# A change to a kernel

A Trainium2 kernel in raw Bass. Each change is traced through the code before it is run; then its result is given, and at the end why.

## The inputs

From the reference program:

~~~python
kernel_name = 'mk_dlrm_tower_d1_rec_r8_109c0c'
~~~

The reference program's inputs, by name, type and shape:

~~~text
dense_ctx: float32 [512, 16]
ids: int32 [512, 32]
tbl_0: float32 [125000, 64]
tbl_1: float32 [1250, 64]
tbl_2: float32 [1250, 64]
tbl_3: float32 [1000, 64]
tbl_4: float32 [1250, 64]
tbl_5: float32 [1000, 64]
tbl_6: float32 [125000, 64]
tbl_7: float32 [1000, 64]
tbl_8: float32 [125000, 64]
tbl_9: float32 [1000, 64]
tbl_10: float32 [1000, 64]
tbl_11: float32 [1000, 64]
tbl_12: float32 [1250, 64]
tbl_13: float32 [1250, 64]
tbl_14: float32 [1250, 64]
tbl_15: float32 [1250, 64]
tbl_16: float32 [12500, 64]
tbl_17: float32 [12500, 64]
tbl_18: float32 [1000, 64]
tbl_19: float32 [1000, 64]
tbl_20: float32 [1250, 64]
tbl_21: float32 [1250, 64]
tbl_22: float32 [12500, 64]
tbl_23: float32 [12500, 64]
tbl_24: float32 [1250, 64]
tbl_25: float32 [12500, 64]
tbl_26: float32 [1250, 64]
tbl_27: float32 [1000, 64]
tbl_28: float32 [1250, 64]
tbl_29: float32 [1000, 64]
tbl_30: float32 [1000, 64]
tbl_31: float32 [1000, 64]
W_top1: float32 [208, 512]
b_top1: float32 [512]
W_top2: float32 [512, 256]
b_top2: float32 [256]
W_top3: float32 [256, 1]
L0_rec_W1: float32 [128, 1024]
L0_rec_b1: float32 [128]
L0_rec_W2: float32 [128, 2048]
L0_rec_b2: float32 [128]
~~~

## The kernel

This version passes the check below.

~~~python
from contextlib import ExitStack
import concourse.bass as bass
from concourse import mybir
ALU = mybir.AluOpType
ACT = mybir.ActivationFunctionType
F32 = mybir.dt.float32
F32R = mybir.dt.float32r
I32 = mybir.dt.int32
P = 128
BANK = 512
B, F, D = 512, 32, 64
NC = 2
N = NC * BANK
UB = N // D
U = B // UB
Q = P // F
NG = UB // Q
T1 = 4
A_ARR, B_ARR = 2, F // Q
HG = 64 // A_ARR
T2 = A_ARR * B_ARR
HSTEP = Q
FAR = "far"
MULT1 = (0, 1, 2, FAR, 3)
PAIRS2 = T2 // 2
RING = 8
SPLIT = ((2, 3), (5,), (10, 11), (12, 13))
RESTS = (2, 3, 6, 7)
GRING = 2
WHOLE = tuple(q for q in range(T2) if not any(q in group for group in SPLIT))
ORDER2 = WHOLE + tuple(q for group in SPLIT for q in group)
NW = len(WHOLE)
PLACE = {q: n for n, q in enumerate(ORDER2)}
BS = 2
GBS = 4
XF = F // 2
XC = P // (NC * XF)
XK = XC * XF
CTX = 16
N1, N2 = 512, 256
HEAD_LOADS = 6
HEAD_PARTS = (slice(0, B - 2 * UB), slice(B - 2 * UB, B))
def build(nc, ids, offs, table, w1a, w1b, w1x, minus, b1, w2, b2, wt1z1, wt1z2, bt1, wt2, bt2, wt3, ctxT, out):
    rows = nc.dram_tensor("rows", (U, 2 * F, N), F32, kind="Internal").ap()
    def field_rows(unit, first, step):
        return bass.AP(rows.tensor, (unit * 2 * F + first) * N, [[N, F], [step * N, Q], [1, N]])
    def side_src(unit, side, c):
        return bass.AP(rows.tensor, (unit * 2 * F + side * XF) * N + c * BANK, [[N, XF], [0, XC], [1, BANK]])
    def store_dst(unit, copy):
        return bass.AP(rows.tensor, (unit * 2 + copy) * F * N, [[NG * D, P], [1, NG * D]])
    ctx = ExitStack()
    with ctx:
        def sb(name, shape, dt=F32):
            return ctx.enter_context(nc.sbuf_tensor(name, shape, dt))
        def pb(name, shape):
            return ctx.enter_context(nc.psum_tensor(name, shape, F32))
        def sem(name):
            return ctx.enter_context(nc.semaphore(name))
        ids_sb = sb("ids_sb", [P, U * NG], I32)
        offs_sb = sb("offs_sb", [P, 1], I32)
        idx = sb("idx", [P, U * NG], I32)
        gathered = sb("gathered", [P, GBS, NG * D])
        same = sb("same", [P, N])
        roll = sb("roll", [P, BS, B_ARR, N])
        x_sides = sb("x_sides", [P, 2, BANK])
        xa = sb("xa", [P, A_ARR, N])
        x1 = sb("x1", [P, N])
        feat1 = sb("feat1", [P, T1, N])
        feat2 = sb("feat2", [P, RING, N])
        feat_x = sb("feat_x", [P, BANK])
        part_x = sb("part_x", [P, BANK], F32R)
        split_x = sb("split_x", [P, BANK], F32R)
        part = sb("part", [P, GRING, 2, N], F32R)
        rest = sb("rest", [P, GRING, 2, N], F32R)
        w1_sb = sb("w1_sb", [P, T1, P])
        w1b_sb = sb("w1b_sb", [P, T1, P])
        w1x_sb = sb("w1x_sb", [P, 2, P])
        w1x_sum = sb("w1x_sum", [P, P])
        w1x_part = sb("w1x_part", [P, P], F32R)
        w1x_split = sb("w1x_split", [P, P], F32R)
        minus_sb = sb("minus_sb", [P, 2])
        w2_sb = sb("w2_sb", [P, T2, P])
        w2_part = sb("w2_part", [P, T2 - NW, P], F32R)
        w2_rest = sb("w2_rest", [P, T2 - NW, P], F32R)
        b1_sb, b2_sb = sb("b1_sb", [P, 1]), sb("b2_sb", [P, 1])
        bt1_sb = sb("bt1_sb", [P, N1 // P])
        bt2_sb = sb("bt2_sb", [P, N2 // P])
        wt3_sb = sb("wt3_sb", [P, N2 // P])
        z1, z2 = sb("z1", [P, B]), sb("z2", [P, B])
        wt1z1_sb, wt1z2_sb = same[:, 0:N1], same[:, N1:2 * N1]
        wt2_sb = x_sides[:].rearrange("p s (k n) -> p (s k) n", n=N2)
        late = roll[:, U % BS]
        t1 = late[:, 0:2].rearrange("p a (n b) -> p (a n) b", b=B)
        t2 = late[:, 2].rearrange("p (n b) -> p n b", b=B)
        y_sb = x1[0:1, 0:B]
        x1_ps = pb("x1_ps", [P, 2, N])
        x2_ps = pb("x2_ps", [P, 2, N])
        head_ps = x1_ps[:].rearrange("p a (n b) -> p (a n) b", b=B)
        top2_ps = x2_ps[:, U % 2].rearrange("p (n b) -> p n b", b=B)
        y_ps = x2_ps[0:1, (U - 1) % 2, 0:B]
        s_ids, s_idx = sem("s_ids"), sem("s_idx")
        s_gather = [sem(f"s_gather{g}") for g in range(GBS)]
        s_store = [sem(f"s_store{g}") for g in range(GBS)]
        s_store_first = sem("s_store_first")
        s_w1, s_w2, s_bias, s_head, s_ctx = sem("s_w1"), sem("s_w2"), sem("s_bias"), sem("s_head"), sem("s_ctx")
        s_sides = sem("s_sides")
        s_same = sem("s_same")
        s_roll = [[sem(f"s_roll{s}_{j}") for j in range(B_ARR)] for s in range(BS)]
        s_xa = [sem(f"s_xa{i}") for i in range(A_ARR)]
        s_w1_ready, s_w2_part, s_w2_rest = sem("s_w1_ready"), sem("s_w2_part"), sem("s_w2_rest")
        s_pair1, s_far, s_pair2 = sem("s_pair1"), sem("s_far"), sem("s_pair2")
        s_part_x, s_split_x, s_part, s_rest = sem("s_part_x"), sem("s_split_x"), sem("s_part"), sem("s_rest")
        s_mult1, s_mult2 = sem("s_mult1"), sem("s_mult2")
        s_x1, s_x2 = sem("s_x1"), sem("s_x2")
        s_top1, s_t1, s_top2, s_t2 = sem("s_top1"), sem("s_t1"), sem("s_top2"), sem("s_t2")
        s_y_ps, s_y, s_out = sem("s_y_ps"), sem("s_y"), sem("s_out")
        def stores(unit):
            return (unit // GBS + (unit % GBS > 0)) * 32
        def mult1(unit, tile):
            return unit * len(MULT1) + MULT1.index(tile) + 1
        def mult2(unit, q):
            return unit * T2 + q + 1
        def pair2(unit, p):
            return unit * PAIRS2 + p + 1
        def group(unit, k):
            return unit * len(SPLIT) + k + 1
        block = ctx.enter_context(nc.Block())
        @block.gpsimd
        def _(pool):
            def gather(u):
                g = u % GBS
                if u == GBS:
                    pool.wait_ge(s_store_first, 32)
                elif u > GBS:
                    pool.wait_ge(s_store[g], stores(u - GBS))
                for n in range(NG):
                    pool.indirect_dma_start(
                        gathered[:, g, n * D:(n + 1) * D], None, table,
                        bass.IndirectOffsetOnAxis(ap=idx[:, u * NG + n:u * NG + n + 1], axis=0)).then_inc(s_gather[g], 16)
            def store(u):
                g = u % GBS
                pool.wait_ge(s_gather[g], (u // GBS + 1) * (16 * NG))
                for copy in range(2):
                    pool.dma_start(store_dst(u, copy), gathered[:, g]).then_inc(s_store[g], 16)
            pool.wait_ge(s_ids, 32)
            nc.gpsimd.tensor_tensor(idx[:], ids_sb[:], offs_sb[:].to_broadcast([P, U * NG]), ALU.add).then_inc(s_idx, 1)
            pool.wait_ge(s_idx, 1)
            gather(0)
            gather(1)
            for u in range(2, U):
                gather(u)
                store(u - 1)
            store(U - 1)
        @block.sync
        def _(sp):
            def stored(u):
                sp.wait_ge(s_store[u % GBS], stores(u))
            def load_same(u):
                sp.dma_start(same[:], field_rows(u, 0, 0)).then_inc(s_same, 16)
            def load_roll(u, j):
                if u >= BS:
                    sp.wait_ge(s_pair2, pair2(u - BS, (T2 - B_ARR + j) // 2))
                sp.dma_start(roll[:, u % BS, j, :], field_rows(u, Q * j, 1)).then_inc(s_roll[u % BS][j], 16)
            def load_sides(u):
                for side in range(2):
                    for c in range(NC):
                        sp.dma_start(x_sides[c * XK:(c + 1) * XK, side], side_src(u, side, c)).then_inc(s_sides, 16)
            def load_xa(u, i):
                if u >= 1:
                    sp.wait_ge(s_pair2, pair2(u - 1, ((i + 1) * B_ARR - 1) // 2))
                src = x1[i:i + (HG - 1) * HSTEP + 1:HSTEP]
                sp.dma_start(xa[:, i, :], src.unsqueeze(1).to_broadcast([HG, Q, N])).then_inc(s_xa[i], 16)
            def load_layer1(u):
                if u >= 1:
                    sp.wait_ge(s_pair1, u * 2)
                load_same(u)
                load_roll(u, 0)
                load_roll(u, 1)
                if u >= 1:
                    sp.wait_ge(s_far, u)
                load_sides(u)
                load_roll(u, 2)
                load_roll(u, 3)
            def load_layer2(u):
                for j in range(T1, B_ARR):
                    load_roll(u, j)
            sp.dma_start(ids_sb[:], ids).then_inc(s_ids, 16)
            sp.dma_start(offs_sb[:], offs).then_inc(s_ids, 16)
            sp.dma_start(w1_sb[:], w1a).then_inc(s_w1, 16)
            sp.dma_start(w1b_sb[:], w1b).then_inc(s_w1, 16)
            sp.dma_start(w1x_sb[:], w1x).then_inc(s_w1, 16)
            sp.dma_start(minus_sb[:], minus).then_inc(s_w1, 16)
            sp.dma_start(b1_sb[:], b1).then_inc(s_bias, 16)
            sp.dma_start(b2_sb[:], b2).then_inc(s_bias, 16)
            sp.dma_start(w2_sb[:], w2).then_inc(s_w2, 16)
            sp.wait_ge(s_gather[0], 16 * NG)
            for copy in range(2):
                sp.dma_start(store_dst(0, copy), gathered[:, 0]).then_inc(s_store_first, 16)
            sp.wait_ge(s_store_first, 32)
            load_layer1(0)
            stored(1)
            load_layer1(1)
            load_layer2(0)
            sp.wait_ge(s_x1, 1)
            for i in range(A_ARR):
                load_xa(0, i)
            load_layer2(1)
            for dst, src in ((bt1_sb, bt1), (bt2_sb, bt2), (wt3_sb, wt3)):
                sp.dma_start(dst[:], src).then_inc(s_head, 16)
            for t in range(U - 1):
                sp.wait_ge(s_x1, t + 2)
                load_xa(t + 1, 0)
                if t + 2 < U:
                    stored(t + 2)
                    load_layer1(t + 2)
                else:
                    sp.dma_start(z1[0:(CTX - 1) * HSTEP + 1:HSTEP], ctxT).then_inc(s_ctx, 16)
                    for dst, src in ((wt1z1_sb, wt1z1), (wt1z2_sb, wt1z2), (wt2_sb, wt2)):
                        sp.dma_start(dst, src).then_inc(s_head, 16)
                load_xa(t + 1, 1)
                if t + 2 < U:
                    load_layer2(t + 2)
            sp.wait_ge(s_y, 1)
            sp.dma_start(out.rearrange("b o -> o b"), y_sb).then_inc(s_out, 16)
            sp.wait_ge(s_out, 16)
        @block.vector
        def _(dve):
            def split_rows(dst, value, rounded, column):
                return nc.vector.scalar_tensor_tensor(dst, rounded.bitcast(F32), minus_sb[:, column:column + 1],
                                                      value, ALU.mult, ALU.add)
            def rolled(u, j):
                dve.wait_ge(s_roll[u % BS][j], (u // BS + 1) * 16)
            def products1(u, n):
                dve.wait_ge(s_same, (u + 1) * 16)
                for j in (2 * n, 2 * n + 1):
                    rolled(u, j)
                if u >= 1:
                    dve.wait_ge(s_mult1, mult1(u - 1, 2 * n + 1))
                tiles = slice(2 * n, 2 * n + 2)
                nc.vector.tensor_tensor(feat1[:, tiles], same[:].unsqueeze(1).to_broadcast([P, 2, N]),
                                        roll[:, u % BS, tiles], ALU.mult).then_inc(s_pair1, 1)
            def products_far(u):
                dve.wait_ge(s_sides, (u + 1) * (16 * 2 * NC))
                if u >= 1:
                    dve.wait_ge(s_split_x, u)
                nc.vector.tensor_tensor(feat_x[:], x_sides[:, 0], x_sides[:, 1], ALU.mult).then_inc(s_far, 1)
            def split_far(u):
                dve.wait_ge(s_part_x, u + 1)
                if u >= 1:
                    dve.wait_ge(s_mult1, mult1(u - 1, FAR))
                split_rows(split_x[:], feat_x[:], part_x[:], 1).then_inc(s_split_x, 1)
            def layer1(u):
                products1(u, 0)
                products_far(u)
                products1(u, 1)
                split_far(u)
            def form_rest(u, k):
                q, n = SPLIT[k][0], len(SPLIT[k])
                slot = q % RING
                dve.wait_ge(s_part, group(u, k))
                nc.vector.tensor_tensor(rest[:, k % GRING, 0:n, :], feat2[:, slot:slot + n, :],
                                        part[:, k % GRING, 0:n, :].bitcast(F32), ALU.subtract).then_inc(s_rest, 1)
            def layer2(u):
                for p in range(PAIRS2):
                    q = 2 * p
                    i, j = divmod(q, B_ARR)
                    if j == 0:
                        dve.wait_ge(s_xa[i], (u + 1) * 16)
                    if i == 0 and j >= T1:
                        rolled(u, j)
                        rolled(u, j + 1)
                    past = u * T2 + q + 2 - RING
                    if past > 0:
                        dve.wait_ge(s_mult2, past)
                    slot = q % RING
                    nc.vector.tensor_tensor(feat2[:, slot:slot + 2, :], xa[:, i, :].unsqueeze(1).to_broadcast([P, 2, N]),
                                            roll[:, u % BS, j:j + 2, :], ALU.mult).then_inc(s_pair2, 1)
                    for k, after in enumerate(RESTS):
                        if after == p:
                            form_rest(u, k)
            dve.wait_ge(s_w1, 64)
            nc.vector.tensor_tensor(w1_sb[:], w1_sb[:], w1b_sb[:], ALU.add).then_inc(s_w1_ready, 1)
            nc.vector.tensor_tensor(w1x_sum[:], w1x_sb[:, 0], w1x_sb[:, 1], ALU.add).then_inc(s_w1_ready, 1)
            dve.wait_ge(s_w1_ready, 2)
            nc.vector.tensor_copy(w1x_part[:], w1x_sum[:]).then_inc(s_w1_ready, 1)
            dve.wait_ge(s_w1_ready, 3)
            split_rows(w1x_split[:], w1x_sum[:], w1x_part[:], 0).then_inc(s_w1_ready, 1)
            dve.wait_ge(s_w2, 16)
            nc.vector.tensor_copy(w2_part[:], w2_sb[:, NW:]).then_inc(s_w2_part, 1)
            dve.wait_ge(s_w2_part, 1)
            nc.vector.tensor_tensor(w2_rest[:], w2_sb[:, NW:], w2_part[:].bitcast(F32), ALU.subtract).then_inc(s_w2_rest, 1)
            layer1(0)
            for t in range(U):
                if t + 1 < U:
                    layer1(t + 1)
                layer2(t)
            dve.wait_ge(s_y_ps, len(HEAD_PARTS))
            nc.vector.tensor_copy(y_sb, y_ps).then_inc(s_y, 1)
        @block.scalar
        def _(act):
            def round_far(u):
                act.wait_ge(s_far, u + 1)
                if u >= 1:
                    act.wait_ge(s_split_x, u)
                nc.scalar.activation(part_x[:], feat_x[:], ACT.Copy).then_inc(s_part_x, 1)
            def round_part(u, k):
                q, n = SPLIT[k][0], len(SPLIT[k])
                slot = q % RING
                act.wait_ge(s_pair2, pair2(u, q // 2))
                if k >= GRING:
                    act.wait_ge(s_mult2, mult2(u, SPLIT[k - GRING][-1]))
                elif u >= 1:
                    act.wait_ge(s_mult2, mult2(u - 1, SPLIT[k - GRING][-1]))
                nc.scalar.activation(part[:, k % GRING, 0:n, :], feat2[:, slot:slot + n, :], ACT.Copy).then_inc(s_part, 1)
            def drain1(u, samples):
                act.wait_ge(s_mult1, (u + 1) * len(MULT1))
                if u >= 1:
                    for i in range(A_ARR):
                        act.wait_ge(s_xa[i], u * 16)
                for b in samples:
                    cols = slice(b * D, (b + 1) * D)
                    last = nc.scalar.activation(x1[:, cols], x1_ps[:, u % 2, cols], ACT.Relu, bias=b1_sb[:],
                                                accum_out=z1[:, u * UB + b:u * UB + b + 1])
                if UB - 1 in samples:
                    last.then_inc(s_x1, 1)
            def drain2(u, samples):
                act.wait_ge(s_mult2, (u + 1) * T2)
                for b in samples:
                    cols = slice(b * D, (b + 1) * D)
                    last = nc.scalar.activation(x2_ps[:, u % 2, cols], x2_ps[:, u % 2, cols], ACT.Relu, bias=b2_sb[:],
                                                accum_out=z2[:, u * UB + b:u * UB + b + 1])
                if UB - 1 in samples:
                    last.then_inc(s_x2, 1)
            def relu_top1(h):
                cols = HEAD_PARTS[h]
                for n in range(N1 // P):
                    act.wait_ge(s_top1, h * (N1 // P) + n + 1)
                    nc.scalar.activation(t1[:, n, cols], head_ps[:, n, cols], ACT.Relu,
                                         bias=bt1_sb[:, n:n + 1]).then_inc(s_t1, 1)
            def relu_top2(h):
                cols = HEAD_PARTS[h]
                for n in range(N2 // P):
                    act.wait_ge(s_top2, h * (N2 // P) + n + 1)
                    nc.scalar.activation(t2[:, n, cols], top2_ps[:, n, cols], ACT.Relu,
                                         bias=bt2_sb[:, n:n + 1]).then_inc(s_t2, 1)
            first, second = range(UB // 2), range(UB // 2, UB)
            act.wait_ge(s_bias, 32)
            round_far(0)
            drain1(0, range(UB))
            for t in range(U - 1):
                round_far(t + 1)
                if t >= 1:
                    drain2(t - 1, first)
                round_part(t, 0)
                round_part(t, 1)
                if t >= 1:
                    drain2(t - 1, second)
                drain1(t + 1, range(UB))
                round_part(t, 2)
                round_part(t, 3)
            act.wait_ge(s_head, 16 * HEAD_LOADS)
            drain2(U - 2, first)
            round_part(U - 1, 0)
            round_part(U - 1, 1)
            drain2(U - 2, second)
            round_part(U - 1, 2)
            round_part(U - 1, 3)
            relu_top1(0)
            drain2(U - 1, range(UB))
            relu_top2(0)
            relu_top1(1)
            relu_top2(1)
        @block.tensor
        def _(pe):
            def chunks(ps, w, x, start, stop):
                for c in range(NC):
                    last = nc.tensor.matmul(ps[:, c * BANK:(c + 1) * BANK], w, x[:, c * BANK:(c + 1) * BANK],
                                            start=start, stop=stop)
                return last
            def chunks_far(ps, start, stop):
                for c in range(NC):
                    held = slice(c * XK, (c + 1) * XK)
                    last = nc.tensor.matmul(ps[:, c * BANK:(c + 1) * BANK], w1x_split[held], split_x[held],
                                            start=start, stop=stop)
                return last
            def layer1(u):
                ps = x1_ps[:, u % 2]
                if u >= 2:
                    pe.wait_ge(s_x1, u - 1)
                for n, tile in enumerate(MULT1):
                    start, stop = n == 0, n == len(MULT1) - 1
                    if tile == FAR:
                        pe.wait_ge(s_split_x, u + 1)
                        chunks_far(ps, start, stop).then_inc(s_mult1, 1)
                    else:
                        pe.wait_ge(s_pair1, u * 2 + tile // 2 + 1)
                        chunks(ps, w1_sb[:, tile, :], feat1[:, tile, :], start, stop).then_inc(s_mult1, 1)
            def layer2(u):
                ps = x2_ps[:, u % 2]
                if u >= 2:
                    pe.wait_ge(s_x2, u - 1)
                for q in range(T2):
                    for k, tiles in enumerate(SPLIT):
                        if q != tiles[0]:
                            continue
                        pe.wait_ge(s_part, group(u, k))
                        for n, g in enumerate(tiles):
                            chunks(ps, w2_part[:, PLACE[g] - NW, :], part[:, k % GRING, n, :], g == 0, False)
                            chunks(ps, w2_rest[:, PLACE[g] - NW, :], part[:, k % GRING, n, :], False, False)
                        pe.wait_ge(s_rest, group(u, k))
                        for n, g in enumerate(tiles):
                            chunks(ps, w2_part[:, PLACE[g] - NW, :], rest[:, k % GRING, n, :],
                                   False, g == T2 - 1).then_inc(s_mult2, 1)
                    if q in WHOLE:
                        pe.wait_ge(s_pair2, pair2(u, q // 2))
                        chunks(ps, w2_sb[:, PLACE[q], :], feat2[:, q % RING, :], q == 0, q == T2 - 1).then_inc(s_mult2, 1)
            def top1(h, units):
                cols = HEAD_PARTS[h]
                pe.wait_ge(s_x2, units)
                for n in range(N1 // P):
                    w = slice(n * P, (n + 1) * P)
                    nc.tensor.matmul(head_ps[:, n, cols], wt1z1_sb[:, w], z1[:, cols], start=True, stop=False)
                    nc.tensor.matmul(head_ps[:, n, cols], wt1z2_sb[:, w], z2[:, cols],
                                     start=False, stop=True).then_inc(s_top1, 1)
            def top2(h):
                cols = HEAD_PARTS[h]
                for n in range(N2 // P):
                    for k in range(N1 // P):
                        if n == 0:
                            pe.wait_ge(s_t1, h * (N1 // P) + k + 1)
                        last = nc.tensor.matmul(top2_ps[:, n, cols], wt2_sb[:, k, n * P:(n + 1) * P],
                                                t1[:, k, cols], start=k == 0, stop=k == N1 // P - 1)
                    last.then_inc(s_top2, 1)
            def top3(h):
                cols = HEAD_PARTS[h]
                for k in range(N2 // P):
                    pe.wait_ge(s_t2, h * (N2 // P) + k + 1)
                    last = nc.tensor.matmul(y_ps[:, cols], wt3_sb[:, k:k + 1], t2[:, k, cols],
                                            start=k == 0, stop=k == N2 // P - 1)
                last.then_inc(s_y_ps, 1)
            pe.wait_ge(s_w1_ready, 4)
            layer1(0)
            layer1(1)
            pe.wait_ge(s_w2_rest, 1)
            for t in range(U - 1):
                if t >= 1:
                    layer1(t + 1)
                layer2(t)
            pe.wait_ge(s_head, 16 * HEAD_LOADS)
            pe.wait_ge(s_ctx, 16)
            pe.wait_ge(s_x1, U)
            top1(0, U - 2)
            layer2(U - 1)
            top2(0)
            top1(1, U)
            top3(0)
            top2(1)
            top3(1)
def kernel(**inputs):
    import numpy as np
    import concourse.bacc as bacc
    from concourse.bass_utils import run_bass_kernel_spmd
    x = {k: np.ascontiguousarray(v) for k, v in inputs.items()}
    tables = [x[f"tbl_{f}"] for f in range(F)]
    starts = np.cumsum([0] + [t.shape[0] for t in tables[:-1]]).astype(np.int32)
    f = np.arange(F)
    hidden = (np.arange(HG) * HSTEP + np.arange(A_ARR)[:, None]).reshape(-1)
    others = np.setdiff1d(np.arange(P), hidden)
    order = np.empty(P, np.int64)
    order[hidden], order[others] = np.arange(64), np.arange(64, P)
    w1 = x["L0_rec_W1"].reshape(P, F, F)[order]
    own = np.repeat(f, Q)
    shift = np.tile(np.arange(Q), F)[:, None] + Q * np.arange(B_ARR)
    to = (own[:, None] + shift) % F
    w1a = w1[:, own[:, None], to[:, :T1]].transpose(1, 2, 0)
    w1b = w1[:, to[:, :T1], own[:, None]].transpose(1, 2, 0).copy()
    w1b[::Q, 0] = 0.0
    near, far = f[:XF], f[XF:]
    w1x = np.stack([w1[:, near, far].T, w1[:, far, near].T], axis=1)
    copy = np.arange(P) % XC
    row = np.repeat(np.arange(HG), Q)[:, None, None] + HG * np.arange(A_ARR)[:, None]
    w2 = x["L0_rec_W2"].reshape(P, 64, F)[:, row, to[:, None, :]].transpose(1, 2, 3, 0).reshape(P, T2, P)
    top1 = x["W_top1"]
    direct = order >= 64
    wt1z1 = np.zeros((P, N1), top1.dtype)
    wt1z1[direct] = top1[order[direct] - 64]
    wt1z1[0:(CTX - 1) * HSTEP + 1:HSTEP] = top1[64 + P:]
    arrays = {
        "ids": x["ids"].reshape(U, Q, NG, F).transpose(3, 1, 0, 2).reshape(P, U * NG),
        "offs": np.repeat(starts, Q).reshape(P, 1),
        "table": np.concatenate(tables, axis=0),
        "w1a": w1a, "w1b": w1b, "w1x": np.tile(np.repeat(w1x, XC, axis=0), (NC, 1, 1)),
        "minus": np.stack([np.where(copy % 2 == 1, -1.0, 0.0), np.where(copy >= 2, -1.0, 0.0)], axis=1).astype(np.float32),
        "b1": x["L0_rec_b1"][order].reshape(P, 1),
        "w2": w2[:, list(ORDER2)], "b2": x["L0_rec_b2"].reshape(P, 1),
        "wt1z1": wt1z1, "wt1z2": top1[64:64 + P],
        "bt1": x["b_top1"].reshape(N1 // P, P).T,
        "wt2": x["W_top2"].reshape(N1 // P, P, N2).transpose(1, 0, 2),
        "bt2": x["b_top2"].reshape(N2 // P, P).T,
        "wt3": x["W_top3"].reshape(N2 // P, P).T,
        "ctxT": x["dense_ctx"].T,
    }
    nc = bacc.Bacc("TRN2", target_bir_lowering=False, num_devices=1)
    feed, aps = {}, []
    for name, a in arrays.items():
        a = np.ascontiguousarray(a)
        feed["in_" + name] = a
        aps.append(nc.dram_tensor("in_" + name, a.shape, mybir.dt.from_np(a.dtype), kind="ExternalInput").ap())
    aps.append(nc.dram_tensor("out_y", (B, 1), F32, kind="ExternalOutput").ap())
    build(nc, *aps)
    return run_bass_kernel_spmd(nc, [feed], core_ids=[0]).results[0]["out_y"]
~~~

## The check

Each version is built for the chip and then run in the instruction-level simulator with its race detector on. The run must end, and the outputs must be finite and agree with the reference within bounds. A version can fail by a data race, a semaphore race, a deadlock, NaN or inf, wrong values, a read of memory that it has not written, or a refusal by the build. The simulator fills memory that was never written with NaN and refuses most reads of bytes that still belong to an earlier tile. The race detector takes semaphore waits and drains, with what follows from them, as order. Queue order serves between TensorE's matmuls and transposes, except in the row-tile case below; on another engine it does not order a compute instruction's write after an earlier compute instruction's read, whatever the distance. It also counts as data races, when nothing orders them, two engines on one PSUM bank and 32-partition quadrant, reads included; two matmuls from different row tiles of one tiling mode into one bank and quadrant; and two Pool instructions in which different Q7 cores both read or both write the same 16 partitions, the cores being counted from each operand's start partition. A wait on an engine's compute instruction covers its earlier compute instructions. Most reads of SBUF or PSUM bytes last written under another tensor's name are refused, padding included.

## Change 1, to the kernel above

~~~diff
--- before.py
+++ after.py
@@ -22,6 +22,7 @@
 HSTEP = Q
 FAR = "far"
 MULT1 = (0, 1, 2, FAR, 3)
+MULT1_FIRST = (0, 1, 2, 3, FAR)
 PAIRS2 = T2 // 2
 RING = 8
 SPLIT = ((2, 3), (5,), (10, 11), (12, 13))
@@ -33,6 +34,8 @@
 PLACE = {q: n for n, q in enumerate(ORDER2)}
 BS = 2
 GBS = 4
+EARLY = 2
+SS = 2
 XF = F // 2
 XC = P // (NC * XF)
 XK = XC * XF
@@ -60,7 +63,7 @@
         offs_sb = sb("offs_sb", [P, 1], I32)
         idx = sb("idx", [P, U * NG], I32)
         gathered = sb("gathered", [P, GBS, NG * D])
-        same = sb("same", [P, N])
+        same = sb("same", [P, SS, N])
         roll = sb("roll", [P, BS, B_ARR, N])
         x_sides = sb("x_sides", [P, 2, BANK])
         xa = sb("xa", [P, A_ARR, N])
@@ -87,7 +90,8 @@
         bt2_sb = sb("bt2_sb", [P, N2 // P])
         wt3_sb = sb("wt3_sb", [P, N2 // P])
         z1, z2 = sb("z1", [P, B]), sb("z2", [P, B])
-        wt1z1_sb, wt1z2_sb = same[:, 0:N1], same[:, N1:2 * N1]
+        warm = sb("warm", [P, 1])
+        wt1z1_sb, wt1z2_sb = same[:, U % SS, 0:N1], same[:, U % SS, N1:2 * N1]
         wt2_sb = x_sides[:].rearrange("p s (k n) -> p (s k) n", n=N2)
         late = roll[:, U % BS]
         t1 = late[:, 0:2].rearrange("p a (n b) -> p (a n) b", b=B)
@@ -97,14 +101,14 @@
         x2_ps = pb("x2_ps", [P, 2, N])
         head_ps = x1_ps[:].rearrange("p a (n b) -> p (a n) b", b=B)
         top2_ps = x2_ps[:, U % 2].rearrange("p (n b) -> p n b", b=B)
-        y_ps = x2_ps[0:1, (U - 1) % 2, 0:B]
+        y_ps = [x2_ps[0:1, (U - 1) % 2, h * BANK:h * BANK + cols.stop - cols.start] for h, cols in enumerate(HEAD_PARTS)]
         s_ids, s_idx = sem("s_ids"), sem("s_idx")
         s_gather = [sem(f"s_gather{g}") for g in range(GBS)]
         s_store = [sem(f"s_store{g}") for g in range(GBS)]
-        s_store_first = sem("s_store_first")
+        s_early = [sem(f"s_early{u}") for u in range(EARLY)]
         s_w1, s_w2, s_bias, s_head, s_ctx = sem("s_w1"), sem("s_w2"), sem("s_bias"), sem("s_head"), sem("s_ctx")
         s_sides = sem("s_sides")
-        s_same = sem("s_same")
+        s_same = [sem(f"s_same{s}") for s in range(SS)]
         s_roll = [[sem(f"s_roll{s}_{j}") for j in range(B_ARR)] for s in range(BS)]
         s_xa = [sem(f"s_xa{i}") for i in range(A_ARR)]
         s_w1_ready, s_w2_part, s_w2_rest = sem("s_w1_ready"), sem("s_w2_part"), sem("s_w2_rest")
@@ -114,10 +118,14 @@
         s_x1, s_x2 = sem("s_x1"), sem("s_x2")
         s_top1, s_t1, s_top2, s_t2 = sem("s_top1"), sem("s_t1"), sem("s_top2"), sem("s_t2")
         s_y_ps, s_y, s_out = sem("s_y_ps"), sem("s_y"), sem("s_out")
+        def xa_src(i):
+            return x1[i:i + (HG - 1) * HSTEP + 1:HSTEP].unsqueeze(1).to_broadcast([HG, Q, N])
         def stores(unit):
-            return (unit // GBS + (unit % GBS > 0)) * 32
+            return (unit // GBS + (unit % GBS >= EARLY)) * 32
+        def made1(unit, tile):
+            return tile + 1 if unit == 0 else T1 + (unit - 1) * 2 + tile // 2 + 1
         def mult1(unit, tile):
-            return unit * len(MULT1) + MULT1.index(tile) + 1
+            return unit * len(MULT1) + (MULT1 if unit else MULT1_FIRST).index(tile) + 1
         def mult2(unit, q):
             return unit * T2 + q + 1
         def pair2(unit, p):
@@ -129,8 +137,8 @@
         def _(pool):
             def gather(u):
                 g = u % GBS
-                if u == GBS:
-                    pool.wait_ge(s_store_first, 32)
+                if GBS <= u < GBS + EARLY:
+                    pool.wait_ge(s_early[u - GBS], 32)
                 elif u > GBS:
                     pool.wait_ge(s_store[g], stores(u - GBS))
                 for n in range(NG):
@@ -147,16 +155,19 @@
             pool.wait_ge(s_idx, 1)
             gather(0)
             gather(1)
-            for u in range(2, U):
+            for u in range(EARLY, U):
                 gather(u)
-                store(u - 1)
+                if u > EARLY:
+                    store(u - 1)
             store(U - 1)
         @block.sync
         def _(sp):
             def stored(u):
                 sp.wait_ge(s_store[u % GBS], stores(u))
             def load_same(u):
-                sp.dma_start(same[:], field_rows(u, 0, 0)).then_inc(s_same, 16)
+                if u >= SS:
+                    sp.wait_ge(s_pair1, made1(u - SS, T1 - 1))
+                sp.dma_start(same[:, u % SS, :], field_rows(u, 0, 0)).then_inc(s_same[u % SS], 16)
             def load_roll(u, j):
                 if u >= BS:
                     sp.wait_ge(s_pair2, pair2(u - BS, (T2 - B_ARR + j) // 2))
@@ -166,19 +177,15 @@
                     for c in range(NC):
                         sp.dma_start(x_sides[c * XK:(c + 1) * XK, side], side_src(u, side, c)).then_inc(s_sides, 16)
             def load_xa(u, i):
-                if u >= 1:
-                    sp.wait_ge(s_pair2, pair2(u - 1, ((i + 1) * B_ARR - 1) // 2))
-                src = x1[i:i + (HG - 1) * HSTEP + 1:HSTEP]
-                sp.dma_start(xa[:, i, :], src.unsqueeze(1).to_broadcast([HG, Q, N])).then_inc(s_xa[i], 16)
+                sp.wait_ge(s_pair2, pair2(u - 1, ((i + 1) * B_ARR - 1) // 2))
+                sp.dma_start(xa[:, i, :], xa_src(i)).then_inc(s_xa[i], 16)
             def load_layer1(u):
-                if u >= 1:
-                    sp.wait_ge(s_pair1, u * 2)
                 load_same(u)
                 load_roll(u, 0)
                 load_roll(u, 1)
-                if u >= 1:
+                if u >= EARLY:
                     sp.wait_ge(s_far, u)
-                load_sides(u)
+                    load_sides(u)
                 load_roll(u, 2)
                 load_roll(u, 3)
             def load_layer2(u):
@@ -194,17 +201,12 @@
             sp.dma_start(b2_sb[:], b2).then_inc(s_bias, 16)
             sp.dma_start(w2_sb[:], w2).then_inc(s_w2, 16)
             sp.wait_ge(s_gather[0], 16 * NG)
-            for copy in range(2):
-                sp.dma_start(store_dst(0, copy), gathered[:, 0]).then_inc(s_store_first, 16)
-            sp.wait_ge(s_store_first, 32)
-            load_layer1(0)
-            stored(1)
-            load_layer1(1)
-            load_layer2(0)
-            sp.wait_ge(s_x1, 1)
-            for i in range(A_ARR):
-                load_xa(0, i)
-            load_layer2(1)
+            sp.dma_start(store_dst(0, 0), gathered[:, 0]).then_inc(s_early[0], 16)
+            for u in range(EARLY):
+                sp.wait_ge(s_early[u], 32)
+                load_layer1(u)
+            for u in range(EARLY):
+                load_layer2(u)
             for dst, src in ((bt1_sb, bt1), (bt2_sb, bt2), (wt3_sb, wt3)):
                 sp.dma_start(dst[:], src).then_inc(s_head, 16)
             for t in range(U - 1):
@@ -220,9 +222,10 @@
                 load_xa(t + 1, 1)
                 if t + 2 < U:
                     load_layer2(t + 2)
-            sp.wait_ge(s_y, 1)
-            sp.dma_start(out.rearrange("b o -> o b"), y_sb).then_inc(s_out, 16)
-            sp.wait_ge(s_out, 16)
+            for h, cols in enumerate(HEAD_PARTS):
+                sp.wait_ge(s_y, h + 1)
+                sp.dma_start(out.rearrange("b o -> o b")[:, cols], y_sb[:, cols]).then_inc(s_out, 16)
+            sp.wait_ge(s_out, 16 * len(HEAD_PARTS))
         @block.vector
         def _(dve):
             def split_rows(dst, value, rounded, column):
@@ -231,14 +234,17 @@
             def rolled(u, j):
                 dve.wait_ge(s_roll[u % BS][j], (u // BS + 1) * 16)
             def products1(u, n):
-                dve.wait_ge(s_same, (u + 1) * 16)
+                dve.wait_ge(s_same[u % SS], (u // SS + 1) * 16)
                 for j in (2 * n, 2 * n + 1):
                     rolled(u, j)
-                if u >= 1:
-                    dve.wait_ge(s_mult1, mult1(u - 1, 2 * n + 1))
+                dve.wait_ge(s_mult1, mult1(u - 1, 2 * n + 1))
                 tiles = slice(2 * n, 2 * n + 2)
-                nc.vector.tensor_tensor(feat1[:, tiles], same[:].unsqueeze(1).to_broadcast([P, 2, N]),
+                nc.vector.tensor_tensor(feat1[:, tiles], same[:, u % SS].unsqueeze(1).to_broadcast([P, 2, N]),
                                         roll[:, u % BS, tiles], ALU.mult).then_inc(s_pair1, 1)
+            def products_first(j):
+                dve.wait_ge(s_same[0], 16)
+                rolled(0, j)
+                nc.vector.tensor_tensor(feat1[:, j], same[:, 0], roll[:, 0, j], ALU.mult).then_inc(s_pair1, 1)
             def products_far(u):
                 dve.wait_ge(s_sides, (u + 1) * (16 * 2 * NC))
                 if u >= 1:
@@ -289,13 +295,17 @@
             nc.vector.tensor_copy(w2_part[:], w2_sb[:, NW:]).then_inc(s_w2_part, 1)
             dve.wait_ge(s_w2_part, 1)
             nc.vector.tensor_tensor(w2_rest[:], w2_sb[:, NW:], w2_part[:].bitcast(F32), ALU.subtract).then_inc(s_w2_rest, 1)
-            layer1(0)
+            for j in range(T1):
+                products_first(j)
+            products_far(0)
+            split_far(0)
             for t in range(U):
                 if t + 1 < U:
                     layer1(t + 1)
                 layer2(t)
-            dve.wait_ge(s_y_ps, len(HEAD_PARTS))
-            nc.vector.tensor_copy(y_sb, y_ps).then_inc(s_y, 1)
+            for h, cols in enumerate(HEAD_PARTS):
+                dve.wait_ge(s_y_ps, h + 1)
+                nc.vector.tensor_copy(y_sb[:, cols], y_ps[h]).then_inc(s_y, 1)
         @block.scalar
         def _(act):
             def round_far(u):
@@ -344,9 +354,28 @@
                     nc.scalar.activation(t2[:, n, cols], top2_ps[:, n, cols], ACT.Relu,
                                          bias=bt2_sb[:, n:n + 1]).then_inc(s_t2, 1)
             first, second = range(UB // 2), range(UB // 2, UB)
+            def store_early(u, copy):
+                act.wait_ge(s_gather[u], 16 * NG)
+                act.dma_start(store_dst(u, copy), gathered[:, u]).then_inc(s_early[u], 16)
+            def sides_early(u):
+                act.wait_ge(s_early[u], 32)
+                if u >= 1:
+                    act.wait_ge(s_far, u)
+                for side in range(2):
+                    for c in range(NC):
+                        act.dma_start(x_sides[c * XK:(c + 1) * XK, side], side_src(u, side, c)).then_inc(s_sides, 16)
             act.wait_ge(s_bias, 32)
+            nc.scalar.activation(warm[:], b1_sb[:], ACT.Relu)
+            store_early(0, 1)
+            store_early(1, 0)
+            store_early(1, 1)
+            sides_early(0)
             round_far(0)
+            sides_early(1)
             drain1(0, range(UB))
+            act.wait_ge(s_x1, 1)
+            for i in range(A_ARR):
+                act.dma_start(xa[:, i, :], xa_src(i)).then_inc(s_xa[i], 16)
             for t in range(U - 1):
                 round_far(t + 1)
                 if t >= 1:
@@ -387,13 +416,13 @@
                 ps = x1_ps[:, u % 2]
                 if u >= 2:
                     pe.wait_ge(s_x1, u - 1)
-                for n, tile in enumerate(MULT1):
+                for n, tile in enumerate(MULT1 if u else MULT1_FIRST):
                     start, stop = n == 0, n == len(MULT1) - 1
                     if tile == FAR:
                         pe.wait_ge(s_split_x, u + 1)
                         chunks_far(ps, start, stop).then_inc(s_mult1, 1)
                     else:
-                        pe.wait_ge(s_pair1, u * 2 + tile // 2 + 1)
+                        pe.wait_ge(s_pair1, made1(u, tile))
                         chunks(ps, w1_sb[:, tile, :], feat1[:, tile, :], start, stop).then_inc(s_mult1, 1)
             def layer2(u):
                 ps = x2_ps[:, u % 2]
@@ -435,7 +464,7 @@
                 cols = HEAD_PARTS[h]
                 for k in range(N2 // P):
                     pe.wait_ge(s_t2, h * (N2 // P) + k + 1)
-                    last = nc.tensor.matmul(y_ps[:, cols], wt3_sb[:, k:k + 1], t2[:, k, cols],
+                    last = nc.tensor.matmul(y_ps[h], wt3_sb[:, k:k + 1], t2[:, k, cols],
                                             start=k == 0, stop=k == N2 // P - 1)
                 last.then_inc(s_y_ps, 1)
             pe.wait_ge(s_w1_ready, 4)
~~~

### Trace

1. Inventory, in diff order.
 - Adds `MULT1_FIRST`, `EARLY = 2`, `SS = 2`. `same` becomes `[P, SS, N]`; `warm [P, 1]` is new.
 - `wt1z1_sb`/`wt1z2_sb` move to `same[:, U % SS]`. `y_ps` becomes two APs, one per head part.
 - `s_store_first` becomes `s_early[0..1]`; `s_same` becomes two semaphores.
 - `xa_src`, `made1` are new; `stores` and `mult1` are altered.
 - Pool: waits of `gather` for units 4 and 5; `store(1)` dropped.
 - SP: `load_same` gets its own wait; `load_layer1` loses the `s_pair1` wait, and its sides for u<2; the start-up is reordered; `load_xa(0, i)` leaves; the output goes in two DMAs.
 - DVE: `products_first` per tile; unit 0's far work comes after it; two `y_sb` copies.
 - ACT: warm activation, early stores, early sides, xa of unit 0.
 - PE: unit 0's order, `made1` waits, `y_ps[h]`.

2. Constants: N=1024, UB=16, U=32, Q=4, NG=4, B_ARR=8, T2=16, PAIRS2=8, XC=4, XK=64, seven split tiles.

3. Space, bytes per partition:
 - ids, offs, idx 1028; gathered 4096; same 8192; roll 65536; x_sides 4096; xa 8192; x1 4096: 95236.
 - feat1 16384, feat2 32768, three far tensors 6144, part and rest 32768: 183300.
 - w1_sb and w1b_sb 4096, w1x_sb 1024, three 512s, minus 8, w2_sb 8192, w2_part and w2_rest 7168: 205324.
 - biases 8, bt1, bt2, wt3 32, z1 and z2 4096, warm 4: 209464.
 The Trainium skill gives 224 KiB less 16 KiB of scratch, about 208 KiB = 212992. Rounding the eight tiny tensors up to 32 bytes adds 200, so about 3.3 KB remain. PSUM is unchanged at eight banks. Semaphores number about 59.

4. Early stores. SP waits `s_gather[0]` at 64 and issues `store_dst(0, 0)`; ACT waits the same value and issues copy 1; both increment `s_early[0]`. Could 32 be met with one store unfinished? The total ever added is 32, so only both complete the count. `s_early[1]` gets both its DMAs from ACT, total 32. Could `gather(4)` raise `s_gather[0]` before ACT's wait has passed? `pool.wait_ge(s_early[u - GBS], 32)` needs ACT's store, which is issued after that wait; unit 5 likewise. The same line protects `gathered` against overwriting.

5. Pool stores: u=2 gathers only; u=3 stores 2; the end stores 31. `stores(2)`=32, `stores(3)`=32, `stores(4)`=(1+0)*32=32, `stores(5)`=32, `stores(6)`=64. Slot 0's first pool store is unit 4, slot 2's is unit 2: the counts agree. `gather(6)` waits `s_store[2]`≥32, from `store(2)`, issued at u=3, earlier on the queue.

6. `same`. Pair1 increments: four from `products_first`, then two per unit. `made1(0,3)`=4, `made1(1,0)`=5, `made1(1,3)`=6, `made1(31,3)`=4+60+2=66. `load_same(2)` waits 4, `load_same(3)` waits 6: each is the last reader of its slot. `s_same[0]` expected at u=2 is 32, at u=30 is 256; the earlier waits on it pass before the reload is issued, since pair1 follows them.

7. The removed `s_pair1` wait: did it also guard `roll`? `load_roll(u, j)` for u≥2 waits `pair2(u-2, (8+j)//2)`, and DVE's `layer2(u-2)` follows `layer1(u-2)` on its queue. A wait on an engine's compute instruction covers its earlier compute instructions, so the products1 reads are covered. Units 0 and 1 write slots 0 and 1 for the first time.

8. `x_sides`. `sides_early(0)` waits `s_early[0]` and issues four DMAs: 64. `sides_early(1)` waits `s_far`≥1, so the wait at 64 cannot be met by unit 1. SP's `load_sides(2)` waits `s_far`≥2, which follows DVE's wait at 128. Writers on two queues are thereby ordered through DVE.

9. feat1 and PE. `mult1(0,1)`=2, `mult1(0,3)`=4, `mult1(0,FAR)`=5. PE runs 0, 1, 2, 3, FAR for unit 0, so 2 frees tiles 0–1 and 4 frees tiles 2–3. For u≥1, `mult1(u,3)`=5u+5 as before. PE waits 1, 2, 3, 4 for unit 0, then 5, 5, 6, 6 in unit 1. Start sits on tile 0, stop on FAR.

10. FAR now ends unit 0's group. `chunks_far` uses partitions 0:64 into bank 0 and 64:128 into bank 1: different row tiles, different banks. Is the first one finished when `drain1(0)` sees 5, given on the second matmul? The Trainium skill says matmuls start and complete in program order, even when packed in different row groups, so the increment covers both.

11. xa of unit 0. ACT waits `s_x1`≥1, its own increment after `drain1(0)`, then reads x1 by DMA into never-written xa. `drain1(1)` waits `s_xa[i]`≥16 before overwriting x1. SP's `load_xa(1, 0)` waits `s_x1`≥2, after that, plus `pair2(0,3)`; so 16 on `s_xa` has one source only. The loop calls `load_xa` with u≥1 only, so `u - 1` never goes negative.

12. Start-up cycle? ACT: bias (SP's early DMAs), gathers 0 and 1 (pool, no dependence), `s_early[0]` (SP's copy, issued on gather 0). SP then loads unit 0, waits `s_early[1]`, loads unit 1 and both layer-2 rolls without a DVE wait. DVE: four products, far on ACT's sides, then `s_part_x`≥1 from `round_far(0)`, which needs only `s_far`≥1. `sides_early(1)` follows with `s_far` already 1. `drain1(0)` needs PE's 5, all available. Steady state: SP's `s_far`≥t+2 comes from DVE's `layer1(t+1)`, ahead of `layer2(t)`. No cycle appears.

13. Head weights. They go into `same` slot 0, last read by unit 30, and into x_sides. SP waits `s_x1`≥32, hence all layer-1 products. The name is still `same`. PE waits `s_head` 96.

14. Tail. `y_ps[0]` is x2_ps slot 1, columns 0:480 (bank 6); `y_ps[1]` is columns 512:544 (bank 7). While DVE copies bank 6, PE runs `top2(1)` in banks 4–5 and `top3(1)` in bank 7; ACT's `relu_top2(1)` reads banks 4–5. `drain2(31)` on banks 6–7 precedes `s_t2`, so `top3(0)` follows it. Were both outputs still in one bank, the early copy would collide; `h * BANK` separates them. y_sb parts are disjoint columns of x1, whose last DMA reader was waited for through `s_xa`. SP waits `s_y` 1, then 2, then `s_out` 32, the full total.

15. Operands: `warm` reads b1_sb after `s_bias` 32 and nothing reads `warm`. ACT DMAs are plain HWDGE copies between DRAM and SBUF or within SBUF. `feat1[:, j]` and `same[:, 0]` are both `[P, N]`.

16. Weighing: no open fault remains. The riskiest new access is ACT's `sides_early(1)` refill of x_sides, closed by `act.wait_ge(s_far, u)`; next is DVE's early read of `y_ps[0]`, closed by the split into banks 6 and 7. The forecast is a pass.

Verdict before the run: it passes the check (chance of passing: 90 in 100).

### Result

The version passed the check. It also gave the right result on a Trainium2 chip.

## Why change 1 passed

A near version failed with a data race:

~~~text
PsumBankConflict: PSUM bank conflict (core 0): PE WRITE(x2_ps) and the earlier DVE READ(x2_ps) both use PSUM bank 6, partitions 0-31, and nothing orders them: the earlier instruction is DVE instruction #521 and engine PE is only synchronized with DVE instructions through #520.
Prior Instruction I-2959 : DVE TensorCopy wait:S[s_y_ps]>=1 out=[dt.float32@x1_set:[[1024, 1], [1, 480]]] in=[dt.float32@x2_ps_set+1024:[[2048, 1], [1, 480]]]  update:S[s_y]++1
[cut]
~~~

From that version to this one:

~~~diff
--- before.py
+++ after.py
@@ -102,5 +102,5 @@
         head_ps = x1_ps[:].rearrange("p a (n b) -> p (a n) b", b=B)
         top2_ps = x2_ps[:, U % 2].rearrange("p (n b) -> p n b", b=B)
-        y_ps = x2_ps[0:1, (U - 1) % 2, 0:B]
+        y_ps = [x2_ps[0:1, (U - 1) % 2, h * BANK:h * BANK + cols.stop - cols.start] for h, cols in enumerate(HEAD_PARTS)]
         s_ids, s_idx = sem("s_ids"), sem("s_idx")
         s_gather = [sem(f"s_gather{g}") for g in range(GBS)]
@@ -306,5 +306,5 @@
             for h, cols in enumerate(HEAD_PARTS):
                 dve.wait_ge(s_y_ps, h + 1)
-                nc.vector.tensor_copy(y_sb[:, cols], y_ps[:, cols]).then_inc(s_y, 1)
+                nc.vector.tensor_copy(y_sb[:, cols], y_ps[h]).then_inc(s_y, 1)
         @block.scalar
         def _(act):
@@ -465,5 +465,5 @@
                 for k in range(N2 // P):
                     pe.wait_ge(s_t2, h * (N2 // P) + k + 1)
-                    last = nc.tensor.matmul(y_ps[:, cols], wt3_sb[:, k:k + 1], t2[:, k, cols],
+                    last = nc.tensor.matmul(y_ps[h], wt3_sb[:, k:k + 1], t2[:, k, cols],
                                             start=k == 0, stop=k == N2 // P - 1)
                 last.then_inc(s_y_ps, 1)
~~~

The tail is where this could most easily have broken. DVE now copies the first head part after `s_y_ps` reaches 1, while PE goes on to `top2(1)` and `top3(1)` with no wait on that copy. What keeps it right is the list `y_ps = [x2_ps[0:1, (U - 1) % 2, h * BANK:...`. Part 0 takes columns 0:480 of slot 1 (bank 6) and part 1 takes columns 512:544 (bank 7). `top2(1)` writes slot 0, banks 4 and 5.

The near version kept `x2_ps[0:1, (U - 1) % 2, 0:B]`, so part 1 lay in columns 480:512, also bank 6. Its message names the pair: a PE write of x2_ps against DVE TensorCopy I-2959, which waits `s_y_ps`>=1 and reads 480 elements, on bank 6, partitions 0-31, with PE synchronized only through DVE #520 while the copy is #521. The PE write is likely `top3(1)`'s matmul.

The columns were disjoint, yet the check counts two engines on one bank and 32-partition quadrant. The Trainium skill's PSUM page agrees: such pairs collide even at disjoint columns.

The earlier kernel also used one bank, but its single copy waited `len(HEAD_PARTS)`, after the last matmul of `top3(1)`. The other new orders hold too: `made1` guards the `same` slots, and `s_far` guards the `x_sides` refill.

The trace in hindsight. The forecast was right. Step 14 decided it: it placed the two outputs in banks 6 and 7, and said that in one bank "the early copy would collide", which the near version's message confirms. Recounted: 209464 bytes against about 208 KiB, 59 semaphores, `made1(31,3)` 66, `s_same[0]` 256 at unit 30, and `s_out` 32 all agree with the code. The pass settles the doubts about the start-up order, the early stores and the refill of `x_sides` for the simulator, and the separate chip run gave the right result. No step rested on left-out lines.

To carry over. When one evacuation of a PSUM result is split so that a copy starts before the remaining matmuls end, check that those matmuls write another bank or quadrant, or wait for the copy; disjoint columns of one bank are not enough.
